# A change to a kernel

A Trainium2 kernel in raw Bass. Each change is traced through the code before it is run; then its result is given, and at the end why.

## The inputs

From the reference program:

~~~python
kernel_name = 'mk_adj_preln_d2_adj_256_b3ee7e'
_drawn_inputs = setup_inputs
def setup_inputs(seed: int = 0):
    np.random.seed(seed)
    _w = jnp.asarray
    def _rec_inputs():
        import jax
        import jax.numpy as jnp
        _gk = jax.random.key(seed)
        x = -0.0005146 + 1 * jax.random.normal(jax.random.fold_in(_gk, 1), (8, 2048, 256), jnp.float32)
        _a = jax.random.bernoulli(jax.random.fold_in(_gk, 2), 0.015625, (8, 2048, 2048))
        _a = jnp.logical_or(_a, jnp.swapaxes(_a, -1, -2))
        _a = jnp.logical_or(_a, jnp.eye(2048, dtype=bool))
        adj = _a.astype(jnp.int32)
        return x, adj
    x, adj = _rec_inputs()
    def _L0_gnn_setup():
        import jax, jax.numpy as jnp
        import numpy as np
        B, N, C, OUT, S = (4, 2048, 256, 256, 25)
        DENSITY = 0.008
        key = jax.random.key(seed)
        kA, kX, kW = jax.random.split(key, 3)
        A = jax.random.bernoulli(kA, DENSITY, (B, N, N)).astype(jnp.int32)
        X = jax.random.normal(kX, (B, N, C), dtype=jnp.float32)
        W = jax.random.normal(kW, (2 * C, OUT), dtype=jnp.float32) * np.float32(1.0 / np.sqrt(2 * C))
        b = jnp.zeros((OUT,), dtype=jnp.float32)
        return {'A': A, 'X': X, 'W': W, 'b': b}
    _L0_gnn_all = _L0_gnn_setup()
    _L0_gnn_in = {k: v for k, v in _L0_gnn_all.items() if k in ('W', 'b', )}
    del _L0_gnn_all
    def _L1_gnn_setup():
        import jax, jax.numpy as jnp
        import numpy as np
        B, N, F_IN, F_OUT = (8, 2048, 256, 256)
        key = jax.random.key(seed)
        k1, k2, k3, k4 = jax.random.split(key, 4)
        inp = jax.random.normal(k1, (B, N, F_IN), dtype=jnp.float32)
        adj = jax.random.randint(k2, (B, N, N), 0, 2, dtype=jnp.int32)
        W = jax.random.normal(k3, (F_IN, F_OUT), dtype=jnp.float32) * (1.414 * (6.0 / (F_IN + F_OUT)) ** 0.5)
        a = jax.random.normal(k4, (2 * F_OUT, 1), dtype=jnp.float32) * (1.414 * (6.0 / (2 * F_OUT + 1)) ** 0.5)
        return {'inp': inp, 'adj': adj, 'W': W, 'a': a}
    _L1_gnn_all = _L1_gnn_setup()
    _L1_gnn_in = {k: v for k, v in _L1_gnn_all.items() if k in ('W', 'a', )}
    del _L1_gnn_all
    return {
        "x": x,
        "adj": adj,
        "L0_gnn_W": _L0_gnn_in["W"],
        "L0_gnn_b": _L0_gnn_in["b"],
        "L1_gnn_W": _L1_gnn_in["W"],
        "L1_gnn_a": _L1_gnn_in["a"],
    }
def setup_inputs(seed=0):
    import zlib
    import numpy as np
    out = dict(_drawn_inputs(seed))
    spreads = {'L0_gnn_b': (0.0, 0.1)}
    factors = {}
    for name, (base, spread) in spreads.items():
        noise = np.random.default_rng([zlib.crc32(name.encode()), seed]).standard_normal(out[name].shape)
        drawn = base * np.exp(spread * noise) if base else spread * noise
        out[name] = jnp.asarray(drawn.astype(out[name].dtype))
    for name, factor in factors.items():
        out[name] = (out[name] * factor).astype(out[name].dtype)
    return out
~~~

## The kernel

This version passes the check below. Parts that the changes do not touch are left out, as marked.

~~~python
from contextlib import ExitStack
import concourse.bass as bass
from concourse import mybir
fp32 = mybir.dt.float32
bf16 = mybir.dt.bfloat16
i32 = mybir.dt.int32
u8 = mybir.dt.uint8
ALU = mybir.AluOpType
ACT = mybir.ActivationFunctionType
AX = mybir.AxisListType
P = 128
NB, N, C = 8, 2048, 256
TILES = N // P
HALF = N // 2
KEEP = 25
ROWS = N + 1
WORD = 8
WORDS = N // WORD
CHUNKS = (13, 12)
PAIRS = TILES // 2
N_FIRST = 6
# ... lines 22 to 24 left out
BLOCKED = 1e30
# ... lines 26 to 28 left out
C_KEY = C_ONE + P
C_COLS = C_KEY + WORDS
class Order:
    def __init__(self, sem):
        self.sem, self.n = sem, 0
    def mark(self, instruction):
        instruction.then_inc(self.sem, 1)
        self.n += 1
        return self.n
def graph_layers(nc, x, adj, W0, b0, W1, a1, const_f, const_i, out):
    ctx = ExitStack()
    with ctx:
# ... lines 41 to 44 left out
        def sem(name):
            return ctx.enter_context(nc.semaphore(name))
        table = [nc.dram_tensor(f"h_table{u}", (ROWS, C), fp32).ap() for u in range(2)]
        edges_t = nc.dram_tensor("edges_t", (NB * N, N), u8).ap()
        x1_dram = nc.dram_tensor("x1_rows", (NB * N, C), fp32).ap()
        x_rows = x.rearrange("b n c -> (b n) c")
# ... lines 51 to 53 left out
        cb = sb("cb", [P, C_COLS], bf16)
        ci = sb("ci", [P, WORD], i32)
        ident, identb, pack = cf[:, C_ID:C_ID + P], cb[:, C_ID:C_ID + P], cb[:, C_PACK:C_PACK + 16]
        one_row, key_row = cb[0:1, C_ONE:C_ONE + P], cb[0:1, C_KEY:C_KEY + WORDS]
        w0 = sb("w0", [P, 4, C], fp32)
        w1 = sb("w1", [P, 2, C + 1], fp32)
        wa1 = sb("wa1", [P, 2, P], fp32)
        bias0 = sb("bias0", [1, C], fp32)
        ones = sb("ones", [1, P], fp32)
        zeros = sb("zeros", [1, 512], bf16)
        zrow = sb("zrow", [1, C], fp32)
        xn = [sb(f"xn{u}", [P, 2, C], fp32) for u in range(2)]
# ... lines 66 to 87 left out
        gb = [sb(f"gb{c}", [P, n + (c > 0), C], fp32) for c, n in enumerate(CHUNKS)]
# ... lines 89 to 96 left out
        h_all = sb("h_all", [P, TILES, C + 1], fp32)
        s1_all = sb("s1_all", [P, N], fp32)
        s2p = sb("s2p", [P, TILES], fp32)
        s2n = sb("s2n", [P, TILES], fp32)
        edge = [sb(f"edge{u}", [P, 2, N], u8) for u in range(2)]
        nbt = sb("nbt", [P, N], bf16)
        val = [sb(f"val{u}", [P, N], fp32) for u in range(2)]
        lk = [sb(f"lk{u}", [P, N], fp32) for u in range(2)]
        hz = [sb(f"hz{u}", [P, C], fp32) for u in range(2)]
        m_t = sb("m_t", [P, 2], fp32)
# ... lines 107 to 110 left out
        xo = sb("xo", [P, 8, C], fp32)
        go = sb("go", [P, 8, C], fp32)
        ps_av = ps("ps_av", [P, 8 * C], fp32)
        ps_c = ps("ps_c", [P, 1024], fp32)
        ps_t = ps("ps_t", [P, 512], fp32)
        ps_l = ps("ps_l", [P, 512], fp32)
# ... lines 117 to 123 stand in the diff
            "h_done", "h_saved", "h_copied", "s1_copied",
            "blocked_ready", "val_ready", "relu_ready", "leaky_ready", "exp_ready", "hz_ready", "av_done",
# ... lines 126 to 131 stand in the diff
        x1_stored = [sem(f"x1_stored{u}") for u in range(2)]
# ... lines 133 to 155 stand in the diff
            def load_edge(bt_, t, u):
                sp.dma_start(edge[u][:, :, :], edges_t[bass.ds(bt_ * N + (t % 8) * 2 * P, 2 * P), :]
# ... lines 158 to 186 stand in the diff
            def store_edges(b, q):
                g4 = b * 4 + q
                wait_apart(sp, "sp_passed", S["edges_ready"], g4 * 4 + 4)
                wait_apart(sp, "sp_passed", S["edges_stored"], g4 * 16 + 16)
                at = 4 * P * (q % 2)
                sp.dma_start(edges_t.rearrange("(b m p) n -> b p m n", p=P, m=TILES)[bass.ds(b, 1)]
                             .rearrange("b p m n -> p (b m) n")[:, :, q * 4 * P:(q + 1) * 4 * P],
                             stage[:, :, at:at + 4 * P]).then_inc(S["edges_stored"], 16)
            store_edges(0, 0)
            def step(b, tb, t, n, a, l, e, w, last):
                v = b * TILES + t
                u = t % 2
# ... lines 199 to 205 stand in the diff
                    if t == 15:
                        wait_apart(sp, "sp_passed", S["edges_stored"], 16 * 4 * eb + 16 * 5)
                    if w:
                        wait_apart(sp, "sp_passed", S["blocked_ready"], (b - 1) * 32 + 2 * t)
                    load_edge(eb, nt, nt % 2)
                if l and not (type(b) is int and b == NB - 1 and t == 15):
                    wait_apart(sp, "sp_passed", S["cat_transposed"], v)
                    wait_apart(sp, "sp_passed", S["stats_ready"], PAIRS + v)
                    if t == 15:
                        for k in range(2):
                            wait_apart(sp, "sp_passed", hn_stored[k], b * 64 + 128)
                        load_l(1 - tb, b + 1, 0, 0)
                    else:
                        load_l(tb, b, t + 1, (t + 1) % 2)
                if a:
                    wait_apart(sp, "sp_passed", S["signed"], v + 5)
                    load_adj(v + 6, u)
                if l:
                    wait_apart(sp, "sp_passed", S["stats_ready"], PAIRS + v + 1)
                    sp.dma_start(x1_dram[bass.ds(v * P, P), :], x1[u][:, :]).then_inc(x1_stored[u], 16)
                if n:
# ... lines 227 to 233 stand in the diff
                wait_apart(sp, "sp_passed", S["res_ready"], f)
                for u in range(2):
                    wait_apart(sp, "sp_passed", x1_stored[u], bt_ * 128 + 128)
                sp.dma_start(xo[:, :, :], x1_dram[bass.ds(bt_ * N + h * HALF, HALF), :]
                             .rearrange("(k p) c -> p k c", p=P)).then_inc(S["xo_in"], 16)
            def store_out(bt_, h, f):
                wait_apart(sp, "sp_passed", S["res_ready"], f + 1)
                sp.dma_start(out_rows[bass.ds(bt_ * N + h * HALF, HALF), :].rearrange("(k p) c -> p k c", p=P),
                             go[:, :, :]).then_inc(S["out_stored"], 16)
            def round_(b, tb, first=False, last=False, drain=False):
                for t in range(TILES):
                    step(b, tb, t, n=0 <= t - N_FIRST < PAIRS and not last and not drain, a=not drain and not (last and t >= 10),
                         l=not drain, e=(not first or t == 15) and not (drain and t == 15), w=not first and not (type(b) is int and b == 1 and t == 0), last=last)
# ... lines 247 to 257 left out
                round_(b, 0)
                round_(b + 1, 1)
            round_(NB - 2, 0)
            round_(NB - 1, 1, last=True)
            round_(NB, 0, drain=True)
            store_out(NB - 1, 1, 2 * NB - 1)
# ... lines 264 to 270 stand in the diff
                    b = b2 + tb
                    for u in range(2):
                        wait_apart(pool, "pool_passed", hn_stored[u], b * 64 + 64)
                    with pool.Fori(0, PAIRS) as i:
                        for u in range(2):
                            g = b * TILES + i * 2 + u
                            wait_apart(pool, "pool_passed", S["idx_ready"], g + 1)
                            k = 0
                            for c, n in enumerate(CHUNKS):
                                wait_apart(pool, "pool_passed", maxed[c], g + 1)
                                for s in range(n):
                                    pool.indirect_dma_start(gb[c][:, s + (c > 0), :], None, table[tb],
# ... lines 283 to 286 left out
        def _(act):
            def sign(k, a, u):
                act.wait_ge(adj_in[u], k * 16 + 16)
                act.wait_ge(S["words_done"], a)
                nc.scalar.activation(sg[:, :], ad[u][:, :], ACT.Sign).then_inc(S["signed"], 1)
            def evacuate_signs(a, col):
                act.wait_ge(S["signs_transposed"], a + 1)
                nc.scalar.activation(bits, sgt.rearrange("p (m n) -> p m n", n=P), ACT.Square).then_inc(S["bits_ready"], 1)
                act.wait_ge(S["edges_stored"], a // 4 * 16)
                nc.scalar.activation(stage[:, :, bass.ds(col, P)], sgt.rearrange("p (m n) -> p m n", n=P), ACT.Relu
                                     ).then_inc(S["edges_ready"], 1)
            def scale_words(a):
                act.wait_ge(S["words_done"], a + 1)
                nc.scalar.activation(wb[:, :], words, ACT.Identity, scale=float(1 << 20)).then_inc(S["words_scaled"], 1)
            def root(q, u, cols):
                act.wait_ge(S["stats_ready"], q + 1)
# ... lines 303 to 332 stand in the diff
                act.wait_ge(S["val_ready"], i + 1)
                act.wait_ge(S["av_done"], i)
                nc.scalar.activation(lk[jj][:, 0:w], val[jj][:, 0:w], ACT.Relu, scale=1 - SLOPE,
                                     bias=s2p[:, bass.ds(j, 1)]).then_inc(S["relu_ready"], 1)
            def exp_part(i, j, jj, sweep):
                act.wait_ge(S["leaky_ready"], i + 1)
                bias = nb[:, bass.ds(j, 1)]
                if sweep == 0:
                    nc.scalar.activation(lk[jj][:, :], lk[jj][:, :], ACT.Exp, bias=bias, accum_out=za[:, bass.ds(j, 1)]
                                         ).then_inc(S["exp_ready"], 1)
                else:
                    nc.scalar.activation(lk[jj][:, 0:HALF], lk[jj][:, 0:HALF], ACT.Exp, bias=bias
                                         ).then_inc(S["exp_ready"], 1)
            def flush(f):
                act.wait_ge(S["sweep_done"], f + 1)
                act.wait_ge(S["out_stored"], f * 16)
                nc.scalar.activation(go[:, :, :], ps_av[:, :].rearrange("p (k c) -> p k c", c=C), ACT.Gelu
                                     ).then_inc(S["gelu_done"], 1)
                load_tables()
            def step(b, i, u, t, n, a, l, new, old, fl, drain):
                v = b * TILES + i * 2 + u
                k = b * PAIRS + i
                it = (b - 1) * 32 + i * 4 + u * 2
                sweep, before = t // 8 % 2, (t - 1) // 8 % 2
                j = i * 4 + u * 2 - 16 * sweep
                j1 = j - 1 if t % 8 else 15
# ... lines 359 to 365 stand in the diff
                    exp_part(it - 2, j2, 0, before)
                    relu_part(it - 1, j1, 1, before)
                if l:
# ... lines 369 to 375 stand in the diff
                    root(PAIRS + v, u, slice(0 if n else 2, 3))
                if a:
                    evacuate_signs(v + 4, (v + 4) % 8 * P)
                if l:
                    act.wait_ge(S["norm_ready"], PAIRS + v + 1)
                    nc.scalar.activation(y1[:, :], x1[u][:, :], ACT.Relu, bias=nmr[u][:, 2:3], scale=rs[u][:, 2:3]
                                         ).then_inc(S["y1_ready"], 1)
                if old:
                    exp_part(it - 1, j1, 1, before)
# ... lines 385 to 390 left out
                if t == 0 and new:
                    act.wait_ge(S["h_saved"], b * TILES)
                    act.wait_ge(S["hz_ready"], (b - 1) * 32)
                    nc.scalar.copy(h_all[:, :, :], h_acc[:, :, :]).then_inc(S["h_copied"], 1)
                if l:
                    act.wait_ge(S["h_done"], v + 1)
                    if not (type(b) is int and b == 0):
                        act.wait_ge(S["s1_copied"], b)
                        act.wait_ge(S["h_copied"], b)
                    nc.scalar.copy(h_acc[:, bass.ds(i * 2 + u, 1), :].rearrange("p a c -> p (a c)"), ps_l[:, 0:C + 1])
                    nc.scalar.copy(s1_acc[:, bass.ds((i * 2 + u) * P, P)], ps_l[:, 384:384 + P]).then_inc(S["h_saved"], 1)
# ... lines 402 to 408 stand in the diff
                        t = t0 + u
                        one = type(b) is int and b == 1
                        fl = {1: b * 2 - 3, 9: b * 2 - 2}.get(t) if not first and not (one and t == 1) else None
                        step(b, i, u, t, n=0 <= t - N_FIRST < PAIRS and not last and not drain, a=not drain and not (last and t >= 12),
                             l=not drain, new=not first, old=not first and not (one and t == 0), fl=fl, drain=drain)
# ... lines 414 to 424 left out
            round_(NB, drain=True)
            step(NB + 1, 0, 0, 0, n=False, a=False, l=False, new=False, old=True, fl=None, drain=True)
            flush(2 * NB - 1)
        @block.vector
        def _(dve):
            order = S["order"]
            V = nc.vector
            def end_order(o):
                dve.wait_ge(order, o.n)
                dve.sem_clear(order)
            def statistics(o, src, slot, u, ready=None):
                n = o.mark(V.bn_stats(bn6[:, slot, :], src))
                dve.wait_ge(order, n)
                ins = V.bn_aggr(mv[u][:, slot, :], bn6[:, slot, :])
                if ready is not None:
                    ins.then_inc(ready, 1)
                else:
                    o.mark(ins)
            def normaliser(o, q, u, cols):
                mean, var = mv[u][:, cols, 0], mv[u][:, cols, 1]
                dve.wait_ge(S["rs0_ready"], q + 1)
                dve.wait_ge(order, o.n)
                n = o.mark(V.tensor_tensor(lt[:, 0, cols], rs0[u][:, cols], rs0[u][:, cols], ALU.mult))
                dve.wait_ge(order, n)
                n = o.mark(V.scalar_tensor_tensor(out=lt[:, 1, cols], in0=var, scalar=EPS, in1=lt[:, 0, cols],
                                                  op0=ALU.add, op1=ALU.mult))
                dve.wait_ge(order, n)
                n = o.mark(V.tensor_scalar(lt[:, 0, cols], lt[:, 1, cols], -0.5, 1.5, ALU.mult, ALU.add))
                dve.wait_ge(order, n)
                n = o.mark(V.tensor_tensor(rs[u][:, cols], rs0[u][:, cols], lt[:, 0, cols], ALU.mult))
                dve.wait_ge(order, n)
                V.scalar_tensor_tensor(out=nmr[u][:, cols], in0=mean, scalar=-1.0, in1=rs[u][:, cols],
                                       op0=ALU.mult, op1=ALU.mult).then_inc(S["norm_ready"], 1)
            def read_words(o, a):
                dve.wait_ge(S["words_scaled"], a + 1)
                V.tensor_tensor(wv[:, :], keyed, wb[:, :], ALU.min).then_inc(S["words_read"], 1)
            def search(o, a, u, find_words, find_nodes):
# ... lines 462 to 466 left out
                if find_nodes:
                    dve.wait_ge(order, nn)
# ... lines 469 to 471 left out
                if find_words:
                    dve.wait_ge(order, nw)
                    nw = o.mark(V.max(top[:, 0:8], wv[:, :]))
                if find_nodes:
                    dve.wait_ge(order, nn)
                    nn = o.mark(V.scalar_tensor_tensor(out=cand[:, :, :], in0=bt[:, :, :], scalar=0.0,
                                                       in1=cand2[:, :, :], op0=ALU.is_gt, op1=ALU.mult))
                if find_words:
                    dve.wait_ge(order, nw)
                    nw = o.mark(V.match_replace(wt[:, :], top[:, 0:8], wv[:, :], 0.0))
                if find_nodes:
                    dve.wait_ge(order, nn)
                    nn = o.mark(V.max(top2[:, 0:8], nodes))
                for r in range(1, 4):
                    if find_words:
                        dve.wait_ge(order, nw)
                        nw = o.mark(V.max(top[:, 8 * r:8 * r + 8], wt[:, :]))
                    if find_nodes:
                        dve.wait_ge(order, nn)
                        nn = o.mark(V.match_replace(work, top2[:, 8 * r - 8:8 * r], nodes if r == 1 else work, 0.0))
                    if find_words and r < 3:
                        dve.wait_ge(order, nw)
                        nw = o.mark(V.match_replace(wt[:, :], top[:, 8 * r:8 * r + 8], wt[:, :], 0.0))
                    if find_words and r == 3:
                        dve.wait_ge(order, nw)
                        nw = o.mark(V.tensor_copy(topi[:, :], top[:, 0:KEEP]))
                    if find_nodes:
                        dve.wait_ge(order, nn)
                        nn = o.mark(V.max(top2[:, 8 * r:8 * r + 8], work))
                if find_words:
                    dve.wait_ge(order, nw)
# ... lines 503 to 505 left out
                if find_nodes:
                    dve.wait_ge(order, nn)
                    V.tensor_scalar(idx[u][:, :], top2[:, 0:KEEP], -1.0, float(N), ALU.mult, ALU.add
                                    ).then_inc(S["idx_ready"], 1)
            def chunk_max(o, c, g, u=0):
# ... lines 511 to 513 left out
                dst = gb[1][:, 0, :] if c == 0 else hl[u][:, 1, :]
                if c:
                    dve.wait_ge(S["cat_transposed"], g)
                V.tensor_reduce(dst, gb[c][:, :, :].rearrange("p k c -> p c k"), AX.X, ALU.max).then_inc(maxed[c], 1)
            o = Order(order)
            V.memset(zrow[:, :], 0.0)
# ... lines 520 to 527 stand in the diff
                                           val[0][:, 0:2 * C].rearrange("p (a o) -> p a o", a=2), ALU.mult))
                dve.wait_ge(order, n)
                n = o.mark(V.tensor_reduce(m_t[:, 0:2], lk[0][:, 0:2 * C].rearrange("p (a o) -> p a o", a=2), AX.X, ALU.add))
                dve.wait_ge(order, n)
                o.mark(V.tensor_copy(w1[:, k, C:C + 1], m_t[:, 1:2]))
# ... lines 533 to 565 stand in the diff
                dve.wait_ge(S["val_ready"], i + 2)
                o.mark(V.tensor_scalar(m_a[:, 1, :], m_t[:, :], -SLOPE, None, ALU.mult))
                n = o.mark(V.scalar_tensor_tensor(out=m_a[:, 0, :], in0=m_t[:, :], scalar=SLOPE - 1,
                                                  in1=s2n[:, bass.ds(j, 2)], op0=ALU.mult, op1=ALU.add))
                dve.wait_ge(order, n)
                o.mark(V.scalar_tensor_tensor(out=nb[:, bass.ds(j, 2)], in0=m_a[:, 0, :], scalar=0.0,
                                              in1=m_a[:, 1, :], op0=ALU.min, op1=ALU.add))
            def item_leaky(o, i, jj, sweep):
                w, q = HALF if sweep else N, lk[jj]
                dve.wait_ge(S["relu_ready"], i + 1)
                V.scalar_tensor_tensor(out=q[:, 0:w], in0=val[jj][:, 0:w], scalar=SLOPE, in1=q[:, 0:w],
                                       op0=ALU.mult, op1=ALU.add).then_inc(S["leaky_ready"], 1)
            def item_rows(o, i, j, jj, sweep):
                if sweep == 0:
                    dve.wait_ge(S["exp_ready"], i + 1)
                    n = o.mark(V.reciprocal(rz[:, bass.ds(j, 1)], za[:, bass.ds(j, 1)]))
                    dve.wait_ge(order, n)
                dve.wait_ge(S["av_done"], i)
                V.tensor_scalar(hz[jj][:, :], h_all[:, bass.ds(j, 1), 0:C].rearrange("p a c -> p (a c)"),
                                rz[:, bass.ds(j, 1)], None, ALU.mult).then_inc(S["hz_ready"], 1)
            def flush(o, f):
                dve.wait_ge(S["gelu_done"], f + 1)
                dve.wait_ge(S["xo_in"], f * 16 + 16)
                dve.wait_ge(order, o.n)
                V.tensor_tensor(go[:, :, :], go[:, :, :], xo[:, :, :], ALU.add).then_inc(S["res_ready"], 1)
            def take_over(o, b):
# ... lines 592 to 594 left out
                V.tensor_copy(s1_all[:, :], s1_acc[:, :]).then_inc(S["s1_copied"], 1)
                dve.wait_ge(order, n)
                wait_apart(dve, "dve_passed", S["s1_copied"], b)
            def step(o, b, i, u, t, n, words, nodes, l, g, new, old, fl, drain):
                v = b * TILES + i * 2 + u
                it = (b - 1) * 32 + i * 4 + u * 2
                sweep, before = t // 8 % 2, (t - 1) // 8 % 2
                j = i * 4 + u * 2 - 16 * sweep
                j1 = j - 1 if t % 8 else 15
                j2 = j - 2 if t % 8 else 14
                if words:
                    read_words(o, v + 3)
# ... lines 607 to 616 stand in the diff
                    dve.wait_ge(x1_stored[u], (b * PAIRS + i) * 16)
                    n1 = o.mark(V.scalar_tensor_tensor(out=x1[u][:, :], in0=ps_l[:, 0:C], scalar=0.0,
# ... lines 619 to 625 stand in the diff
                    dve.wait_ge(order, n1)
                    n1 = o.mark(V.bn_stats(bn6[:, 2, :], x1[u][:, :]))
                    if n:
                        dve.wait_ge(order, n3)
                        o.mark(V.bn_aggr(mv[u][:, 0, :], bn6[:, 0, :]))
                        o.mark(V.bn_aggr(mv[u][:, 1, :], bn6[:, 1, :]))
                    dve.wait_ge(order, n1)
# ... lines 633 to 639 stand in the diff
                    normaliser(o, PAIRS + v, u, slice(0 if n else 2, 3))
                if g:
                    chunk_max(o, 0, v + 1)
# ... lines 643 to 649 stand in the diff
                    item_bounds(o, it, j)
                if new and not t:
                    wait_apart(dve, "dve_passed", S["h_copied"], b)
                if old and t:
                    item_rows(o, it - 1, j1, 1, before)
                if new:
                    item_leaky(o, it, 0, sweep)
            def round_(b, first=False, last=False, drain=False):
                def pair(i, t0):
                    o = Order(order)
                    for u in range(2):
# ... lines 661 to 663 left out
                        step(o, b, i, u, t, n=0 <= t - N_FIRST < PAIRS and not last and not drain,
                             words=not drain and not (last and t >= 13), nodes=not drain and not (last and t >= 14),
                             l=not drain, g=not drain and not (last and t == 15),
                             new=not first, old=not first and not (one and t == 0), fl=fl, drain=drain)
# ... lines 668 to 679 left out
            round_(NB, drain=True)
            o = Order(order)
            step(o, NB + 1, 0, 0, 0, n=False, words=False, nodes=False, l=False, g=False, new=False, old=True,
                 fl=None, drain=True)
            flush(o, 2 * NB - 1)
        @block.tensor
        def _(pe):
            T = nc.tensor
            def transpose_signs(a):
                pe.wait_ge(S["signed"], a + 1)
                pe.wait_ge(S["edges_ready"], a)
                pe.wait_ge(S["words_read"], a)
                for m in range(TILES):
                    ins = T.transpose(sgt[:, m * P:(m + 1) * P], sg[:, m * P:(m + 1) * P], identb)
                ins.then_inc(S["signs_transposed"], 1)
            def make_words(a):
# ... lines 696 to 700 left out
                for m in range(TILES):
                    ins = T.matmul(keyed[:, m * 16:(m + 1) * 16], bits[:, m, :], pack, start=False, stop=m == TILES - 1)
                ins.then_inc(S["words_done"], 1)
            def av(i, jj):
                pe.wait_ge(S["exp_ready"], i + 1)
                pe.wait_ge(S["hz_ready"], i + 1)
                for k in range(8):
                    ins = T.matmul(ps_av[:, k * C:(k + 1) * C], lk[jj][:, k * P:(k + 1) * P], hz[jj][:, :],
                                   start=False, stop=False)
                ins.then_inc(S["av_done"], 1)
# ... lines 711 to 715 left out
            def close_sweep():
                for k in range(4):
                    ins = T.matmul(ps_av[:, k * 512:(k + 1) * 512], zeros[0:1, 0:P], zeros[0:1, :], start=False, stop=True)
                ins.then_inc(S["sweep_done"], 1)
            def step(b, i, u, t, a, l, old):
                v = b * TILES + i * 2 + u
                it = (b - 1) * 32 + i * 4 + u * 2
                if l:
                    pe.wait_ge(l_in[u], (b * PAIRS + i) * 32 + 32)
                    pe.wait_ge(maxed[1], v + 2)
                    for k in range(4):
                        ins = T.transpose(ps_t[:, k * P:(k + 1) * P], hl[u][:, k // 2, k % 2 * P:(k % 2 + 1) * P], ident)
                    ins.then_inc(S["cat_transposed"], 1)
# ... lines 729 to 732 left out
                    T.matmul(ps_l[:, 0:C], ones[:, :], bias0[:, :], start=False, stop=True).then_inc(S["out0_done"], 1)
# ... lines 734 to 739 left out
                if l:
                    pe.wait_ge(S["y1_ready"], v + 1)
                    for k in range(2):
                        ins = T.transpose(ps_t[:, k * P:(k + 1) * P], y1[:, k * P:(k + 1) * P], ident)
                    ins.then_inc(S["y1_transposed"], 1)
                if a:
                    make_words(v + 4)
                if l:
                    pe.wait_ge(S["h1t_ready"], v + 1)
                    for k in range(2):
                        T.matmul(ps_l[:, 0:C + 1], h1t[:, k, :], w1[:, k, :], start=k == 0, stop=k == 1)
                    for k in range(2):
                        ins = T.matmul(ps_l[:, 384:384 + P], wa1[:, k, :], h1t[:, k, :], start=k == 0, stop=k == 1)
                    ins.then_inc(S["h_done"], 1)
                if old:
                    av(it - 1, 1)
# ... lines 756 to 767 stand in the diff
                        t = t0 + u
                        step(b, i, u, t, a=not drain and not (last and t >= 12), l=not drain,
                             old=not first and not (type(b) is int and b == 1 and t == 0))
                for t0, i0, end in SECTIONS[last]:
                    if end == i0 + 1:
                        pair(i0, t0)
# ... lines 774 to 781 left out
            round_(NB, drain=True)
# ... lines 783 to 807 left out
~~~

## The check

Each version is built for the chip and then run in the instruction-level simulator with its race detector on. The run must end, and the outputs must be finite and agree with the reference within bounds. A version can fail by a data race, a semaphore race, a deadlock, NaN or inf, wrong values, a read of memory that it has not written, or a refusal by the build. The simulator fills memory that was never written with NaN and refuses most reads of bytes that still belong to an earlier tile. The race detector takes semaphore waits and drains, with what follows from them, as order. Queue order serves between TensorE's matmuls and transposes, except in the row-tile case below; on another engine it does not order a compute instruction's write after an earlier compute instruction's read, whatever the distance. It also counts as data races, when nothing orders them, two engines on one PSUM bank and 32-partition quadrant, reads included; two matmuls from different row tiles of one tiling mode into one bank and quadrant; and two Pool instructions in which different Q7 cores both read or both write the same 16 partitions, the cores being counted from each operand's start partition. A wait on an engine's compute instruction covers its earlier compute instructions. Most reads of SBUF or PSUM bytes last written under another tensor's name are refused, padding included.

## Change 1, to the kernel above

~~~diff
--- before.py
+++ after.py
@@ -117,7 +117,7 @@
         sgt = ps_c[:, :].bitcast(bf16)
         words, keyed = ps_c[:, 0:WORDS], ps_c[:, WORDS:2 * WORDS]
         S = {n: sem(n) for n in (
-            "consts_in", "weights_ready", "ones_ready", "zrow_stored",
+            "consts_in", "weights_in", "bf16_ready", "weights_ready", "ones_ready", "zeros_ready", "zrow_stored",
             "signed", "signs_transposed", "bits_ready", "edges_ready", "edges_stored", "words_done", "words_scaled", "words_read",
             "idx_ready", "stats_ready", "ln_ready", "rs0_ready", "norm_ready", "hn_ready",
             "agg_ready", "cat_transposed", "cat_ready", "out0_done", "y1_ready", "y1_transposed", "h1t_ready",
@@ -126,6 +126,7 @@
             "sweep_done", "gelu_done", "xo_in", "res_ready", "out_stored", "order",
             "sp_passed", "pool_passed", "dve_passed")}
         adj_in = [sem(f"adj_in{u}") for u in range(2)]
+        first_in = [sem(f"first_in{m}") for m in range(PAIRS)]
         xn_in = [sem(f"xn_in{u}") for u in range(2)]
         hn_stored = [sem(f"hn_stored{u}") for u in range(2)]
         l_in = [sem(f"l_in{u}") for u in range(2)]
@@ -133,23 +134,27 @@
         edge_in = [sem(f"edge_in{u}") for u in range(2)]
         gathered = [sem(f"gathered{c}") for c in range(len(CHUNKS))]
         maxed = [sem(f"maxed{c}") for c in range(len(CHUNKS))]
+        def blocked_of(jj, drain):
+            return gb[0][:, 0:4, :].rearrange("p k c -> p (k c)").bitcast(bf16) if drain and jj else nbt
         SECTIONS = {False: [(0, 0, 1), (2, 1, 3), (6, 3, 4), (8, 4, 5), (10, 5, 7), (14, 7, 8)],
                     True: [(0, 0, 1), (2, 1, 4), (8, 4, 5), (10, 5, 6), (12, 6, 7), (14, 7, 8)]}
         def wait_apart(engine, name, semaphore, value):
             engine.wait_ge(semaphore, value)
             engine.sem_inc(S[name], 1)
+        def first_rows(m):
+            return h_all[:, 2 * m:2 * m + 2, 0:C]
         block = ctx.enter_context(nc.Block())
         @block.sync
         def _(sp):
             def load_adj(a, u):
                 sp.dma_start(ad[u][:, :], adj_rows[bass.ds(a * P, P), :]).then_inc(adj_in[u], 16)
-            def load_xn(m, u):
-                sp.dma_start(xn[u][:, :, :], x_rows[bass.ds(m * 2 * P, 2 * P), :].rearrange("(k p) c -> p k c", p=P)
-                             ).then_inc(xn_in[u], 16)
-            def store_hn(tb, k, m, u):
+            def load_xn(m, dst, loaded):
+                sp.dma_start(dst, x_rows[bass.ds(m * 2 * P, 2 * P), :].rearrange("(k p) c -> p k c", p=P)
+                             ).then_inc(loaded, 16)
+            def store_hn(tb, k, m, u, src):
                 wait_apart(sp, "sp_passed", S["hn_ready"], m + 1)
-                sp.dma_start(table[tb][k * 2 * P:(k + 1) * 2 * P, :].rearrange("(k p) c -> p k c", p=P),
-                             xn[u][:, :, :]).then_inc(hn_stored[u], 16)
+                sp.dma_start(table[tb][k * 2 * P:(k + 1) * 2 * P, :].rearrange("(k p) c -> p k c", p=P), src
+                             ).then_inc(hn_stored[u], 16)
             def load_l(tb, b, t, u):
                 sp.dma_start(xl[u][:, :], x_rows[bass.ds(b * N + t * P, P), :]).then_inc(l_in[u], 16)
                 sp.dma_start(hl[u][:, 0, :], table[tb][t * P:(t + 1) * P, :]).then_inc(l_in[u], 16)
@@ -158,29 +163,25 @@
                              .rearrange("(k p) n -> p k n", p=P)).then_inc(edge_in[u], 16)
             sp.dma_start(cf[:, :], const_f[:, 0:C_PACK]).then_inc(S["consts_in"], 16)
             sp.dma_start(val[1][:, 0:C_COLS], const_f).then_inc(S["consts_in"], 16)
-            load_xn(0, 0)
-            load_xn(1, 1)
+            sp.dma_start(ci[:, :], const_i).then_inc(S["consts_in"], 16)
             load_adj(0, 0)
+            for m in range(PAIRS):
+                load_xn(m, first_rows(m), first_in[m])
             load_adj(1, 1)
-            sp.dma_start(ci[:, :], const_i).then_inc(S["consts_in"], 16)
-            sp.dma_start(w0[:, :, :], W0.rearrange("(k p) o -> p k o", p=P)).then_inc(S["consts_in"], 16)
-            sp.dma_start(w1[:, :, 0:C], W1.rearrange("(k p) o -> p k o", p=P)).then_inc(S["consts_in"], 16)
-            sp.dma_start(bias0[:, :], b0.rearrange("(a o) -> a o", a=1)).then_inc(S["consts_in"], 16)
+            sp.dma_start(w0[:, :, :], W0.rearrange("(k p) o -> p k o", p=P)).then_inc(S["weights_in"], 16)
+            sp.dma_start(w1[:, :, 0:C], W1.rearrange("(k p) o -> p k o", p=P)).then_inc(S["weights_in"], 16)
+            sp.dma_start(bias0[:, :], b0.rearrange("(a o) -> a o", a=1)).then_inc(S["weights_in"], 16)
             sp.dma_start(val[0][:, 0:2 * C], a1.rearrange("f a -> a f").partition_broadcast(P)
-                         if False else a1.rearrange("f a -> a f").to_broadcast([P, 2 * C])).then_inc(S["consts_in"], 16)
+                         if False else a1.rearrange("f a -> a f").to_broadcast([P, 2 * C])).then_inc(S["weights_in"], 16)
             sp.sem_inc(S["edges_stored"], 16)
-            for m in range(PAIRS):
-                store_hn(0, m, m, m % 2)
-                if m + 2 < PAIRS:
-                    wait_apart(sp, "sp_passed", hn_stored[m % 2], 16 * (m // 2 + 1))
-                    load_xn(m + 2, m % 2)
-                if m % 2:
-                    a = m // 2
-                    wait_apart(sp, "sp_passed", S["signed"], a + 1)
-                    load_adj(2 + a, a % 2)
             wait_apart(sp, "sp_passed", S["ones_ready"], 1)
             for tb in range(2):
                 sp.dma_start(table[tb][N:ROWS, :], zrow[:, :]).then_inc(S["zrow_stored"], 16)
+            for m in range(PAIRS):
+                store_hn(0, m, m, m % 2, first_rows(m))
+            for a in range(4):
+                wait_apart(sp, "sp_passed", S["signed"], a + 1)
+                load_adj(2 + a, a % 2)
             for u in range(2):
                 wait_apart(sp, "sp_passed", hn_stored[u], 16 * PAIRS // 2)
             load_l(0, 0, 0, 0)
@@ -199,7 +200,7 @@
                 if n:
                     m = (b + 1) * PAIRS + t - N_FIRST
                     wait_apart(sp, "sp_passed", hn_stored[u], (b + 1) * 64 + (t - N_FIRST) // 2 * 16)
-                    load_xn(m, u)
+                    load_xn(m, xn[u][:, :, :], xn_in[u])
                 if e:
                     nt = (t + 1) % 16
                     eb = b - 1 + (t + 1) // 16
@@ -227,7 +228,7 @@
                     if t == N_FIRST:
                         wait_apart(sp, "sp_passed", maxed[1], b * TILES + 1)
                         wait_apart(sp, "sp_passed", S["cat_transposed"], b * TILES)
-                    store_hn(1 - tb, t - N_FIRST, m, u)
+                    store_hn(1 - tb, t - N_FIRST, m, u, xn[u][:, :, :])
                 if t % 4 == 3 and l and not (last and t == 15):
                     store_edges(b + (t + 1) // 16, (t + 1) // 4 % 4)
             def load_xo(bt_, h, f):
@@ -264,7 +265,7 @@
             wait_apart(sp, "sp_passed", S["out_stored"], 16 * 2 * NB)
         @block.gpsimd
         def _(pool):
-            nc.gpsimd.memset(zeros[:, :], 0.0).then_inc(S["ones_ready"], 2)
+            nc.gpsimd.memset(zeros[:, :], 0.0).then_inc(S["zeros_ready"], 1)
             pool.wait_ge(S["zrow_stored"], 32)
             with pool.Fori(0, NB, 2) as b2:
                 for tb in range(2):
@@ -303,30 +304,32 @@
                 nc.scalar.activation(lnv[u][:, cols], mv[u][:, cols, 1], ACT.Ln, bias=EPS).then_inc(S["ln_ready"], 1)
                 act.wait_ge(S["ln_ready"], q + 1)
                 nc.scalar.activation(rs0[u][:, cols], lnv[u][:, cols], ACT.Exp, scale=-0.5).then_inc(S["rs0_ready"], 1)
-            def norm_pair(q, m, u):
+            def norm_pair(q, u, rows):
                 act.wait_ge(S["norm_ready"], q + 1)
                 for k in range(2):
-                    ins = nc.scalar.activation(xn[u][:, k, :], xn[u][:, k, :], ACT.Relu,
+                    ins = nc.scalar.activation(rows[:, k, :], rows[:, k, :], ACT.Relu,
                                                bias=nmr[u][:, k:k + 1], scale=rs[u][:, k:k + 1])
                 ins.then_inc(S["hn_ready"], 1)
             def load_tables():
                 act.add_instruction(mybir.InstLoadActFuncSet(name=nc.get_next_instruction_name(), engine=mybir.EngineType.Activation,
                                                              act_func_set_id=EXP_AND_LN, ins=[], outs=[]))
+            def first_masks(a):
+                sign(a // 2, a, a % 2)
+                evacuate_signs(a, a * P)
+                scale_words(a)
             load_tables()
-            act.wait_ge(S["consts_in"], 16 * 7)
+            first_masks(0)
             for m in range(PAIRS):
                 u = m % 2
-                act.wait_ge(xn_in[u], 16 * (m // 2 + 1))
+                act.wait_ge(first_in[m], 16)
                 root(m, u, slice(0, 2))
-                norm_pair(m, m, u)
-                if m % 2:
-                    sign(m // 4, m // 2, m // 2 % 2)
-                    evacuate_signs(m // 2, m // 2 * P)
-                    scale_words(m // 2)
-            def blocked(i, k, jj, u, cols):
+                norm_pair(m, u, first_rows(m))
+            for a in range(1, 4):
+                first_masks(a)
+            def blocked(i, k, jj, u, cols, drain):
                 act.wait_ge(edge_in[u], k * 16 + 16)
-                act.wait_ge(S["val_ready"], i)
-                nc.scalar.activation(nbt[:, cols], edge[u][:, jj, cols], ACT.Identity, scale=BLOCKED, bias=-BLOCKED
+                act.wait_ge(S["val_ready"], i - drain)
+                nc.scalar.activation(blocked_of(jj, drain)[:, cols], edge[u][:, jj, cols], ACT.Identity, scale=BLOCKED, bias=-BLOCKED
                                      ).then_inc(S["blocked_ready"], 1)
             def relu_part(i, j, jj, sweep):
                 w = HALF if sweep else N
@@ -359,7 +362,7 @@
                 j2 = j - 2 if t % 8 else 14
                 cols = slice(HALF, N) if sweep else slice(0, N)
                 if new:
-                    blocked(it, k - PAIRS, 0, u, cols)
+                    blocked(it, k - PAIRS, 0, u, cols, drain and t > 0)
                 if fl is not None:
                     flush(fl)
                 if old:
@@ -369,7 +372,7 @@
                     act.wait_ge(S["cat_transposed"], v + 1)
                     nc.scalar.copy(hcat[:, :, :], ps_t[:, :].rearrange("p (k n) -> p k n", n=P)).then_inc(S["cat_ready"], 1)
                 if new:
-                    blocked(it + 1, k - PAIRS, 1, u, cols)
+                    blocked(it + 1, k - PAIRS, 1, u, cols, drain)
                 if a:
                     sign(k + 2, v + 4, u)
                 if l:
@@ -402,7 +405,7 @@
                 if a:
                     scale_words(v + 4)
                 if n:
-                    norm_pair(PAIRS + v, (b + 1) * PAIRS + i * 2 + u - N_FIRST, u)
+                    norm_pair(PAIRS + v, u, xn[u])
             def round_(b, first=False, last=False, drain=False):
                 def pair(i, t0):
                     for u in range(2):
@@ -520,8 +523,24 @@
             V.memset(ones[:, :], 1.0).then_inc(S["ones_ready"], 1)
             for c in range(len(CHUNKS)):
                 dve.sem_inc(maxed[c], 1)
-            dve.wait_ge(S["consts_in"], 16 * 7)
-            o.mark(V.tensor_copy(cb[:, :], val[1][:, 0:C_COLS]))
+            dve.wait_ge(S["consts_in"], 16 * 3)
+            V.tensor_copy(cb[:, :], val[1][:, 0:C_COLS]).then_inc(S["bf16_ready"], 1)
+            for m in range(PAIRS):
+                u = m % 2
+                dve.wait_ge(first_in[m], 16)
+                if m >= 2:
+                    dve.wait_ge(S["hn_ready"], m - 1)
+                dve.wait_ge(order, o.n)
+                statistics(o, first_rows(m)[:, 0, :], 0, u)
+                statistics(o, first_rows(m)[:, 1, :], 1, u, S["stats_ready"])
+                if m >= 1:
+                    normaliser(o, m - 1, 1 - u, slice(0, 2))
+                if m == 2:
+                    read_words(o, 0)
+                    search(o, 0, 0, True, False)
+                    search(o, 0, 0, False, True)
+            normaliser(o, PAIRS - 1, 1, slice(0, 2))
+            dve.wait_ge(S["weights_in"], 16 * 4)
             for k in range(2):
                 n = o.mark(V.tensor_tensor(lk[0][:, 0:2 * C].rearrange("p (a o) -> p a o", a=2),
                                            w1[:, k, 0:C].unsqueeze(1).to_broadcast([P, 2, C]),
@@ -533,33 +552,23 @@
                 n = o.mark(V.tensor_copy(wa1[:, k, :], m_t[:, 0:1].to_broadcast([P, P])))
                 dve.wait_ge(order, n)
             V.engine_nop().then_inc(S["weights_ready"], 1)
-            for m in range(PAIRS):
-                u = m % 2
-                dve.wait_ge(xn_in[u], 16 * (m // 2 + 1))
-                if m >= 2:
-                    dve.wait_ge(S["hn_ready"], m - 1)
-                dve.wait_ge(order, o.n)
-                statistics(o, xn[u][:, 0, :], 0, u)
-                statistics(o, xn[u][:, 1, :], 1, u, S["stats_ready"])
-                if m >= 1:
-                    normaliser(o, m - 1, 1 - u, slice(0, 2))
-                if m in (2, 4, 6):
-                    a = m // 2 - 1
-                    read_words(o, a)
-                    search(o, a, (a + 1) % 2, True, a > 0)
-            normaliser(o, PAIRS - 1, 1, slice(0, 2))
+            read_words(o, 1)
+            search(o, 1, 0, True, False)
+            read_words(o, 2)
+            search(o, 2, 1, True, True)
             chunk_max(o, 0, 0)
             end_order(o)
-            def item_value(o, i, j, jj, sweep):
+            def item_value(o, i, j, jj, sweep, drain):
+                off = blocked_of(jj, drain)
                 if not (type(i) is int and i < 2):
                     wait_apart(dve, "dve_passed", S["leaky_ready"], i - 1)
                 wait_apart(dve, "dve_passed", S["blocked_ready"], i + 1)
                 if sweep:
-                    V.tensor_tensor(val[jj][:, 0:HALF], nbt[:, HALF:N], s1_all[:, HALF:N], ALU.add
+                    V.tensor_tensor(val[jj][:, 0:HALF], off[:, HALF:N], s1_all[:, HALF:N], ALU.add
                                     ).then_inc(S["val_ready"], 1)
                     return
                 dve.wait_ge(order, o.n)
-                V.tensor_tensor_reduce(out=val[jj][:, :], in0=nbt[:, :], in1=s1_all[:, :], scale=1.0, scalar=-3e38,
+                V.tensor_tensor_reduce(out=val[jj][:, :], in0=off[:, :], in1=s1_all[:, :], scale=1.0, scalar=-3e38,
                                        op0=ALU.add, op1=ALU.max, accum_out=m_t[:, jj:jj + 1]
                                        ).then_inc(S["val_ready"], 1)
             def item_bounds(o, i, j):
@@ -607,10 +616,13 @@
                 if l:
                     chunk_max(o, 1, v, u)
                 if new and t:
-                    item_value(o, it, j, 0, sweep)
+                    item_value(o, it, j, 0, sweep, drain)
                 if old:
-                    item_rows(o, it - 2, j2, 0, before)
+                    if not drain:
+                        item_rows(o, it - 2, j2, 0, before)
                     item_leaky(o, it - 1, 1, before)
+                    if drain:
+                        item_rows(o, it - 2, j2, 0, before)
                 if l:
                     dve.wait_ge(S["out0_done"], v + 1)
                     dve.wait_ge(l_in[u], (b * PAIRS + i) * 32 + 32)
@@ -619,7 +631,7 @@
                                                        in1=xl[u][:, :], op0=ALU.max, op1=ALU.add))
                     if n:
                         m = (b + 1) * PAIRS + i * 2 + u - N_FIRST
-                        dve.wait_ge(xn_in[u], (b + 1) * 64 + (i - N_FIRST // 2) * 16 + 16)
+                        dve.wait_ge(xn_in[u], b * 64 + (i - N_FIRST // 2) * 16 + 16)
                         dve.wait_ge(S["hn_ready"], m - 1)
                         n2 = o.mark(V.bn_stats(bn6[:, 0, :], xn[u][:, 0, :]))
                         n3 = o.mark(V.bn_stats(bn6[:, 1, :], xn[u][:, 1, :]))
@@ -633,7 +645,7 @@
                     V.bn_aggr(mv[u][:, 2, :], bn6[:, 2, :]).then_inc(S["stats_ready"], 1)
                 if new and not t:
                     take_over(o, b)
-                    item_value(o, it, j, 0, sweep)
+                    item_value(o, it, j, 0, sweep, drain)
                 if nodes:
                     search(o, v + 3, u, words, nodes)
                 if l:
@@ -643,7 +655,7 @@
                 if fl is not None:
                     flush(o, fl)
                 if new:
-                    item_value(o, it + 1, j + 1, 1, sweep)
+                    item_value(o, it + 1, j + 1, 1, sweep, drain)
                 if old and not t:
                     item_rows(o, it - 1, j1, 1, before)
                 if new and sweep == 0:
@@ -756,12 +768,15 @@
                     if t % 8 == 0:
                         close_sweep()
             pe.sem_inc(S["av_done"], 1)
-            pe.wait_ge(S["consts_in"], 16 * 7)
-            pe.wait_ge(S["ones_ready"], 3)
-            pe.wait_ge(S["weights_ready"], 1)
+            pe.wait_ge(S["bf16_ready"], 1)
+            pe.wait_ge(S["ones_ready"], 1)
+            pe.wait_ge(S["zeros_ready"], 1)
             for a in range(4):
                 transpose_signs(a)
                 make_words(a)
+            pe.wait_ge(S["consts_in"], 16 * 3)
+            pe.wait_ge(S["weights_in"], 16 * 4)
+            pe.wait_ge(S["weights_ready"], 1)
             def round_(b, first=False, last=False, drain=False):
                 def pair(i, t0):
                     for u in range(2):
~~~

### Trace

1. Hunks, in order.
- Semaphores: `weights_in`, `bf16_ready`, `zeros_ready` and `first_in[0..7]` are added.
- Helpers: `blocked_of` picks `nbt` or a bf16 view of `gb[0]`; `first_rows(m)` is a slice of `h_all`.
- SP: `load_xn` and `store_hn` take an address; prologue DMAs are reordered, the weights count on their own semaphore, and the x rows go to `h_all`.
- SP step: the same calls use `xn[u]`.
- Pool: the `zeros` memset signals `zeros_ready`.
- ACT: the prologue does mask 0, then 8 norm pairs, then masks 1 to 3; `blocked` gets `drain`.
- DVE: the prologue keeps the bf16 copy first and moves the weights after the statistics; mask searches are split; `item_value` gets `drain`; rows and leaky swap in the drain; the `xn_in` target drops by 64.
- PE: the start waits are split around the mask loop.

2. Constant counts. `consts_in` gets cf, val[1] and ci: 3*16=48, the waited `16 * 3`. `weights_in` gets w0, w1, bias0 and a1: 64, the waited `16 * 4`. Each wait is for the full total, so no partial sum can meet it. The old ACT wait on all constants is gone. The printed ACT prologue reads `ad`, `sg`, PSUM, `mv`, `lnv` and `h_all`, none of them a loaded constant. PE reads `identb`, `pack` and `key_row` from `cb`, covered by `bf16_ready`. `ident`, `w0` and `bias0` are first used in rounds, after its later waits.

3. `zeros` and `ones`. The Pool memset gives `zeros_ready` 1, DVE gives `ones_ready` 1, and PE waits for both. SP waits `ones_ready` 1 before storing `zrow`. That value now comes only from the DVE memset of `ones`, which follows the memset of `zrow`, and the wait covers it.

4. Adjacency loads. `sign(a // 2, a, a % 2)`: a=0 waits adj_in[0]>=16, a=1 adj_in[1]>=16, a=2 adj_in[0]>=32, a=3 adj_in[1]>=32. SP loads 0 and 1, then 2 after signed 1, 3 after signed 2, 4 after signed 3 and 5 after signed 4. Round 0 step 0 then wants `(k+2)*16+16` = 48 on adj_in[0], from loads 0, 2 and 4. Each refill follows its buffer's reader.

5. Can the prologue lock? ACT begins with mask 0, needing `signs_transposed` 1 and `words_done` 1 from PE. PE needs the bf16 copy, which DVE issues before any wait on ACT. DVE m=0 needs only `first_in[0]`. At m=1 the normaliser waits rs0_ready 1, which ACT gives after mask 0. At m=2 DVE waits hn_ready 1 and does normaliser(1), then `read_words(o, 0)` on words_scaled 1, already given. PE's mask 1 waits signed 2 and words_read 1.
ACT ends norm_pair(7) after `normaliser(o, PAIRS - 1, 1, ...)`, which precedes the weights on DVE. SP waits hn_ready 1..8 in the stores, then signed 1, which is long past. ACT's mask 2 then has adj_in[0] 32. PE's mask 2 waits words_read 2 from DVE's `read_words(o, 1)`, and mask 3 waits words_read 3 from `read_words(o, 2)`. Each DVE read waits for words_scaled of its own mask only. No cycle appears.

6. `wb` and `ps_c` reuse. scale_words(1) overwrites `wb` after words_done 2. That follows PE's transpose 1, which waited words_read 1. DVE's PSUM read of `keyed` is ordered before later PE and ACT use of the bank by the same chain.

7. `first_rows`. The slice is [P,2,256] of rows 257 wide, and the eight slices are disjoint. Who orders the in-place Relu? DVE reads for m, then normaliser(m) gives norm_ready m+1, for which ACT waits. SP stores after hn_ready m+1. `mv[u]` reuse at m waits hn_ready m-1, so pair m-2 is finished. The stores share `hn_stored[u]`, four each, and the only next waits are for 64, the complete total.
When does `h_all` get its real data? ACT copies `h_acc` at round 1, t=0. SP waited both hn_stored totals before `load_l(0, 0, 0, 0)`; PE waits l_in and ACT waits on PE, so the DMA reads of `h_all` are ordered earlier.

8. `xn` in rounds. The first load of `xn[0]` is now at round 0, t=6. DVE waits `b * 64 + (i - 3) * 16 + 16`: i=3 gives 16 and i=6 gives 64; round 1 starts at 80. Loads per round per buffer are 4, so this matches. norm_pair gets `xn[u]`, indexed the same way.

9. Weights on DVE, moved later. `val[0]`, `lk[0]` and `m_t` are staging until round 1, and nothing printed in the prologue uses them meanwhile. `weights_ready` still follows a wait on the last mark.

10. Search split. Before: words 0; words 1 with nodes 0 into idx[0]; words 2 with nodes 1 into idx[1]. Now: words 0, nodes 0 to idx[0]; words 1; words 2 with nodes 1 to `idx[1]` by `search(o, 2, 1, True, True)`. idx_ready ends at 2 as before. Nodes 0 now directly follows words 0. Does its first instruction wait on the last words mark? Those lines (462 to 466, 469 to 471 and 503 to 505) are left out, so this stays open; the printed later stages each wait on `nn`. A call with nodes only is also made by the passing code at the last t=13, but with other waits in between. `top2` is next written after many order waits, so the idx read is covered.

11. Drain alias. gb[0][:, 0:4, :] is 1024 fp32, viewed as 2048 bf16, contiguous, the shape of `nbt`. ACT and DVE pick it by the same (jj, drain): for jj=0 both give nbt, and for jj=1 both give gb[0], at t=0 too. ACT's differing flag `drain and t > 0` changes only the wait.
Waits: at drain t=0, it=(8-1)*32=224, `blocked(224)` waits val_ready 224, so item 223, the last mixed user of nbt, is read. `blocked(225)` waits 224 and writes gb[0]. Its last reader is chunk_max(0, 127) in step t=14 of round 7, earlier on DVE than value 223, and a wait on an instruction covers earlier ones. The gathers into gb[0] were awaited by that chunk_max. At t=1, blocked(226) waits 225: item 224, the previous nbt reader, is done. blocked(227) waits 226: item 225, the gb[0] reader, is done. The final pair, 254 and 255, waits 253 and 254, covering 252 and 253. The read is under gb0's own name, after a full ACT write of the columns read (HALF to N in sweep 1).

12. Rows and leaky swapped. Does leaky(it-1) need rows(it-2)? It needs relu(it-1), which waits av_done it-1. With the initial increment that means av(it-3), whose hz came from rows(it-3) in the previous step. ACT does exp(it-2) first, on leaky it-2 from the previous step. Flush at t=1 and t=9 needs av(it-3), not av(it-2). For the final step, it=256: leaky(255) needs av(253), fed at t=15. Rows and leaky share no written buffer, so no hazard arises. Closed.

13. Weighing. No printed line yields a fault. The riskiest new access is ACT's write of `gb[0]` in the drain, closed by `act.wait_ge(S["val_ready"], i - drain)`, behind chunk_max on DVE's queue. The remaining doubt is the unseen head of `search`, where a missing wait would give a data race. The forecast is a pass.

Verdict before the run: it passes the check (chance of passing: 80 in 100).

### Result

The version passed the check.

## Why change 1 passed

A near version failed with a semaphore race:

~~~text
SemaphoreRace: DVE (I-6732) waits for semaphore $150 xn_in0 >= 16, which can be met by SP (I-55) (incremented it to 16) and also by SP (I-61) (incremented it to 64): on hardware the wait may pass after either.
~~~

From that version to this one (the hunks that bear on the fault; 9 others are left out):

~~~diff
--- before.py
+++ after.py
@@ -127,4 +127,5 @@
             "sp_passed", "pool_passed", "dve_passed")}
         adj_in = [sem(f"adj_in{u}") for u in range(2)]
+        first_in = [sem(f"first_in{m}") for m in range(PAIRS)]
         xn_in = [sem(f"xn_in{u}") for u in range(2)]
         hn_stored = [sem(f"hn_stored{u}") for u in range(2)]
@@ -146,7 +149,7 @@
             def load_adj(a, u):
                 sp.dma_start(ad[u][:, :], adj_rows[bass.ds(a * P, P), :]).then_inc(adj_in[u], 16)
-            def load_xn(m, u, dst):
+            def load_xn(m, dst, loaded):
                 sp.dma_start(dst, x_rows[bass.ds(m * 2 * P, 2 * P), :].rearrange("(k p) c -> p k c", p=P)
-                             ).then_inc(xn_in[u], 16)
+                             ).then_inc(loaded, 16)
             def store_hn(tb, k, m, u, src):
                 wait_apart(sp, "sp_passed", S["hn_ready"], m + 1)
@@ -161,9 +164,9 @@
             sp.dma_start(cf[:, :], const_f[:, 0:C_PACK]).then_inc(S["consts_in"], 16)
             sp.dma_start(val[1][:, 0:C_COLS], const_f).then_inc(S["consts_in"], 16)
+            sp.dma_start(ci[:, :], const_i).then_inc(S["consts_in"], 16)
             load_adj(0, 0)
             for m in range(PAIRS):
-                load_xn(m, m % 2, first_rows(m))
+                load_xn(m, first_rows(m), first_in[m])
             load_adj(1, 1)
-            sp.dma_start(ci[:, :], const_i).then_inc(S["weights_in"], 16)
             sp.dma_start(w0[:, :, :], W0.rearrange("(k p) o -> p k o", p=P)).then_inc(S["weights_in"], 16)
             sp.dma_start(w1[:, :, 0:C], W1.rearrange("(k p) o -> p k o", p=P)).then_inc(S["weights_in"], 16)
@@ -198,5 +201,5 @@
                     m = (b + 1) * PAIRS + t - N_FIRST
                     wait_apart(sp, "sp_passed", hn_stored[u], (b + 1) * 64 + (t - N_FIRST) // 2 * 16)
-                    load_xn(m, u, xn[u][:, :, :])
+                    load_xn(m, xn[u][:, :, :], xn_in[u])
                 if e:
                     nt = (t + 1) % 16
@@ -319,13 +322,13 @@
             for m in range(PAIRS):
                 u = m % 2
-                act.wait_ge(xn_in[u], 16 * (m // 2 + 1))
+                act.wait_ge(first_in[m], 16)
                 root(m, u, slice(0, 2))
                 norm_pair(m, u, first_rows(m))
             for a in range(1, 4):
                 first_masks(a)
-            def blocked(i, k, jj, u, cols):
+            def blocked(i, k, jj, u, cols, drain):
                 act.wait_ge(edge_in[u], k * 16 + 16)
-                act.wait_ge(S["val_ready"], i)
-                nc.scalar.activation(nbt[:, cols], edge[u][:, jj, cols], ACT.Identity, scale=BLOCKED, bias=-BLOCKED
+                act.wait_ge(S["val_ready"], i - drain)
+                nc.scalar.activation(blocked_of(jj, drain)[:, cols], edge[u][:, jj, cols], ACT.Identity, scale=BLOCKED, bias=-BLOCKED
                                      ).then_inc(S["blocked_ready"], 1)
             def relu_part(i, j, jj, sweep):
@@ -521,9 +524,9 @@
             for c in range(len(CHUNKS)):
                 dve.sem_inc(maxed[c], 1)
-            dve.wait_ge(S["consts_in"], 16 * 2)
+            dve.wait_ge(S["consts_in"], 16 * 3)
             V.tensor_copy(cb[:, :], val[1][:, 0:C_COLS]).then_inc(S["bf16_ready"], 1)
             for m in range(PAIRS):
                 u = m % 2
-                dve.wait_ge(xn_in[u], 16 * (m // 2 + 1))
+                dve.wait_ge(first_in[m], 16)
                 if m >= 2:
                     dve.wait_ge(S["hn_ready"], m - 1)
@@ -625,5 +632,5 @@
                     if n:
                         m = (b + 1) * PAIRS + i * 2 + u - N_FIRST
-                        dve.wait_ge(xn_in[u], (b + 1) * 64 + (i - N_FIRST // 2) * 16 + 16)
+                        dve.wait_ge(xn_in[u], b * 64 + (i - N_FIRST // 2) * 16 + 16)
                         dve.wait_ge(S["hn_ready"], m - 1)
                         n2 = o.mark(V.bn_stats(bn6[:, 0, :], xn[u][:, 0, :]))
~~~

The easiest place to break was the early load of all eight x pairs. SP now issues them back to back, with no wait between them, into separate `first_rows(m)`, so several are in flight at once.

The near version counted them on `xn_in[m % 2]`, four loads to a semaphore. Its readers waited `16 * (m // 2 + 1)`. The message says `xn_in0 >= 16` can be met by SP I-55 or by SP I-61, which brought it to 64. These are likely the loads of pairs 0 and 6. The Trainium skill's DMA page gives the rule: up to 16 engines each add one on their own, so increments from a later DMA can fill the count of an earlier one.

Here `load_xn(m, first_rows(m), first_in[m])` gives each load its own semaphore. ACT and DVE both wait `first_in[m]` for 16, its whole total.

The kernel before the change shared `xn_in[u]` safely, because `wait_apart(sp, "sp_passed", hn_stored[m % 2], 16 * (m // 2 + 1))` stood before each reload. That wait left with the removed loop. In the rounds, `xn_in[u]` keeps such a wait on `hn_stored[u]`, and the DVE target drops by 64 because the prologue's four loads per buffer no longer count there.

On a chip. No chip run of this version is shown, and a pass in the simulator leaves that open.

The trace in hindsight. The forecast was right. One detail is false: step 2 lists `sg` among what ACT's prologue reads, but `sign` writes `sg` from `ad`, and the list omits `rs` and `nmr`, which `norm_pair` reads. Its conclusion stands, since none of these is a loaded constant. Step 8 comes nearest to the deciding place: it recounts the rounds' targets correctly as 16, 64 and 80. Step 2 applies the whole-total rule to the constants. No step applies it to the eight x loads in flight; step 1 only lists `first_in[0..7]`, and step 5 uses `first_in[0]` for progress. The fault that the near version had was therefore never tested, and step 13 ranks the drain write to `gb[0]` as the riskiest access instead. Step 10 rests on the left-out head of `search`; the pass settles that doubt for the simulator's checks. Steps 11 and 12 recount correctly.

To carry over. When DMA loads that used to be separated by a wait are issued together, check that each load with its own reader wait has its own semaphore, or that the wait is for the total of all loads in flight, and recount the later targets on the old semaphore.
